# An extra block of small Vector, Scalar and Tensor engine operations at the end of the node-table phase, with results that feed nothing

A Trainium2 kernel in Tile, reviewed for correctness before it was run.

## The reference

~~~python
import numpy as np
import jax
import jax.numpy as jnp
def _softmax(x, axis=-1):
    return jax.nn.softmax(x, axis=axis)
def _gelu(x):
    return jax.nn.gelu(x, approximate=True)
def _silu(x):
    return jax.nn.silu(x)
def _sigmoid(x):
    return jax.nn.sigmoid(x)
def _layernorm(x, axis=-1, eps=1e-05):
    m = jnp.mean(x, axis=axis, keepdims=True)
    v = jnp.var(x, axis=axis, keepdims=True)
    return (x - m) / jnp.sqrt(v + eps)
def _scatter_add(tgt, idx, src, axis=0):
    return tgt.at[idx].add(src)
def _segment_sum(src, seg, n):
    return jax.ops.segment_sum(src, seg, n)
kernel_name = 'mk_gnn_preln_d1_gnn_r8_d8cb73'
def setup_inputs(seed: int=0):
    np.random.seed(seed)
    _w = jnp.asarray
    def _rec_inputs():
        import jax
        import jax.numpy as jnp
        _gk = jax.random.key(seed)
        x = -0.0001006 + 1 * jax.random.normal(jax.random.fold_in(_gk, 1), (12500, 48), jnp.float32)
        src = jax.random.randint(jax.random.fold_in(_gk, 2), (400000,), 0, 12500, jnp.int32)
        dst = jnp.minimum((12500 * jax.random.uniform(jax.random.fold_in(_gk, 3), (400000,)) ** 2.0).astype(jnp.int32), 99999)
        _o = jnp.argsort(dst, stable=True)
        src = src[_o]
        dst = dst[_o]
        edge_attr_32 = 0.000189758 + 1.00013 * jax.random.normal(jax.random.fold_in(_gk, 11), (400000, 32), jnp.float32)
        return (x, src, dst, edge_attr_32)
    x, src, dst, edge_attr_32 = _rec_inputs()
    def _L0_gnn_setup():
        import jax, jax.numpy as jnp
        import numpy as np
        N_NODES = 12500
        key = jax.random.key(seed)
        k1, k2, k3, k4, k5, k6 = jax.random.split(key, 6)
        node_dim, edge_dim, hidden = (48, 32, 128)
        E = 200000
        x = jax.random.normal(k1, (N_NODES, node_dim), dtype=jnp.float32)
        edge_index = jax.random.randint(k2, (2, E), 0, N_NODES, dtype=jnp.int64)
        edge_attr = jax.random.normal(k3, (E, edge_dim), dtype=jnp.float32)
        in_dim = 2 * node_dim + edge_dim
        s1 = 1.0 / np.sqrt(in_dim)
        s2 = 1.0 / np.sqrt(hidden)
        W1 = jax.random.uniform(k4, (in_dim, hidden), minval=-s1, maxval=s1, dtype=jnp.float32)
        b1 = jax.random.uniform(k5, (hidden,), minval=-s1, maxval=s1, dtype=jnp.float32)
        W2 = jax.random.uniform(k6, (hidden, node_dim), minval=-s2, maxval=s2, dtype=jnp.float32)
        b2 = jnp.zeros((node_dim,), dtype=jnp.float32)
        return {'x': x, 'edge_index': edge_index, 'edge_attr': edge_attr, 'W1': W1, 'b1': b1, 'W2': W2, 'b2': b2}
    _L0_gnn_all = _L0_gnn_setup()
    _L0_gnn_in = {k: v for k, v in _L0_gnn_all.items() if k in ('W1', 'b1', 'W2', 'b2')}
    del _L0_gnn_all
    return {'x': x, 'src': src, 'dst': dst, 'edge_attr_32': edge_attr_32, 'L0_gnn_W1': _L0_gnn_in['W1'], 'L0_gnn_b1': _L0_gnn_in['b1'], 'L0_gnn_W2': _L0_gnn_in['W2'], 'L0_gnn_b2': _L0_gnn_in['b2']}
def reference(x, src, dst, edge_attr_32, L0_gnn_W1, L0_gnn_b1, L0_gnn_W2, L0_gnn_b2):
    import jax
    import jax.numpy as jnp
    def _L0_gnn_ref(x, edge_index, edge_attr, W1, b1, W2, b2):
        import jax, jax.numpy as jnp
        import numpy as np
        N_NODES = 12500
        src, dst = (edge_index[0], edge_index[1])
        x_i = x[dst]
        x_j = x[src]
        tmp = jnp.concatenate([x_i, x_j, edge_attr], axis=1)
        h = jax.nn.relu(tmp @ W1 + b1)
        msg = h @ W2 + b2
        out = jax.ops.segment_sum(msg, dst, num_segments=N_NODES)
        return out
    edge_index = jnp.stack([src, dst])
    h = jnp.maximum(_layernorm(x, axis=-1), 0.0)
    x = x + _L0_gnn_ref(h, edge_index, edge_attr_32, L0_gnn_W1, L0_gnn_b1, L0_gnn_W2, L0_gnn_b2)
    return x
_drawn_inputs = setup_inputs
def setup_inputs(seed=0):
    import zlib
    import numpy as np
    out = dict(_drawn_inputs(seed))
    spreads = {'L0_gnn_b2': (0.0, 0.1)}
    factors = {}
    for name, (base, spread) in spreads.items():
        noise = np.random.default_rng([zlib.crc32(name.encode()), seed]).standard_normal(out[name].shape)
        drawn = base * np.exp(spread * noise) if base else spread * noise
        out[name] = jnp.asarray(drawn.astype(out[name].dtype))
    for name, factor in factors.items():
        out[name] = (out[name] * factor).astype(out[name].dtype)
    return out
~~~

## The kernel before

This version passed the check below.

~~~python
from contextlib import ExitStack
import concourse.bass as bass
import concourse.tile as tile
from concourse import mybir
from concourse.masks import make_identity
from concourse._compat import with_exitstack
F32 = mybir.dt.float32
I32 = mybir.dt.int32
AF = mybir.ActivationFunctionType
ALU = mybir.AluOpType
AX = mybir.AxisListType
PSUM = bass.MemoryType.PSUM
DRAM = bass.MemoryType.DRAM
P = 128
N, D, DE, HID, E = 12500, 48, 32, 128, 400000
NR = 98
NPAD = P * NR
ROWS = 99 * P
NT = E // P
T = 8
CE = T * P
NCH = (NT + T - 1) // T
BUFS = 8
W = 80
GQ = 12
OFF = -(NCH - 3) % GQ
L = 1024
FAR = L - W
END_L = 4 * W
MID = FAR / 2
BLK = 512
STORE = 2
NOUT = NPAD + L
PIECES = 8
PIECE = NOUT // PIECES
FIRST = 8 * T
HALF = (W - 1) / 2
K = W + DE
I16 = mybir.dt.int16
U8 = mybir.dt.uint8
BF16 = mybir.dt.bfloat16
COLS = 1
END = NT // T
PARTS = (
    (True, 0, 19, 1),
    (True, 19, 20, 20),
    (True, 39, 20, 40),
    (True, 59, 16, 60),
    (False, 75, 16, 76),
    (False, 91, 16, 92),
    (False, 107, 16, 108),
    (False, 123, 16, 124),
    (False, 139, 16, 140),
)
PART = sum(n for _, _, n, _ in PARTS)
BASE = 156
DVE_PARTS = sum(dve for dve, *_ in PARTS)
BT0 = 16512
SEG0 = 130720
SEG_SIZE = 8 * L
SEG, NEXT, SEG2 = 160, 161, 162
PLACE0 = 163
WIDTH = 164
SLOTS = (NCH + 2 + P - 1) // P
MOST = 32
def tiles_of(first, part):
    n = (END - first) * part // P
    return [first + (P * (j + 1) + part - 1) // part - 1 for j in range(n)]
BYCOLS = tiles_of(COLS, PART)
TURNED = {c: [j for j, of in enumerate(BYCOLS) if of == c] for c in set(BYCOLS)}
def turned_at(c):
    return ((), (T - 1,), (T // 2 - 1, T - 1))[len(TURNED.get(c, ()))]
def gathered_at(c):
    return [t for t in range(min(T, NT - c * T)) if t not in turned_at(c)]
EPS = 1e-5
G = 5
GTPI = 125
GNIT = NT // GTPI
GNACC = 4
def node_tables(nc, tc, keep, bt, x, ident, w1, b1, tab_a, tab_b, loads, most, check, rest):
    slices = [(0, 8), (8, 16), (24, 20), (44, 20), (64, 20), (84, 14)]
    ns = len(slices)
    x_v = x.rearrange("(p r) d -> p r d", p=P)
    tb_v = tab_b[:NPAD, :].rearrange("(p r) h -> p r h", p=P)
    ta_v = tab_a[:NPAD, :].rearrange("(p r) h -> p r h", p=P)
    with ExitStack() as es:
        node = es.enter_context(tc.tile_pool(name="node", bufs=3))
        tabs = es.enter_context(tc.tile_pool(name="tabs", bufs=2))
        ps_t = es.enter_context(tc.tile_pool(name="ps_t", bufs=3, space=PSUM))
        ps_n = es.enter_context(tc.tile_pool(name="ps_n", bufs=3, space=PSUM))
        ps_s = es.enter_context(tc.tile_pool(name="ps_s", bufs=1, space=PSUM))
        es.enter_context(tc.manual_schedule())
        eps = keep.tile([P, 1], F32, name="eps")
        nc.vector.memset(eps, EPS)
        wb = keep.tile([2 * D, 2, HID], F32, name="wb")
        wa = keep.tile([2 * D + 1, 2, HID], F32, name="wa")
        nc.vector.memset(wb, 0.0)
        nc.vector.memset(wa, 0.0)
        xs = []
        for j, (r0, rb) in enumerate(slices):
            t = keep.tile([P, rb, D], F32, name=f"xs{j}")
            nc.sync.dma_start(t, x_v[:, r0 : r0 + rb, :])
            xs.append(t)
        for k in range(2):
            nc.scalar.dma_start(wb[k * D : (k + 1) * D, k, :], w1[D : 2 * D, :])
        for k in range(2):
            nc.scalar.dma_start(wa[k * D : (k + 1) * D, k, :], w1[:D, :])
            nc.scalar.dma_start(wa[2 * D :, k, :], b1.rearrange("(o h) -> o h", o=1))
        first = keep.tile([P, 1], F32, name="first")
        nc.scalar.activation(first, eps, AF.Sqrt)
        hts = []
        for j, (r0, rb) in enumerate(slices):
            ht = keep.tile([2 * D + 1, rb // 2, P], F32, name=f"ht{j}")
            nc.gpsimd.memset(ht[2 * D :, :, :], 1.0)
            hts.append(ht)
        loads()
        each = ps_s.tile([P, 2, NR], F32, name="each")
        total, rstd = each[:, 0, :], each[:, 1, :]
        sqs = {}
        def centre(j):
            r0, rb = slices[j]
            h = xs[j]
            of = total[:, r0 : r0 + rb]
            nc.vector.tensor_reduce(of, h, AX.X, ALU.add)
            nc.vector.scalar_tensor_tensor(
                h, of.unsqueeze(2).to_broadcast([P, rb, D]), -1.0 / D, h,
                op0=ALU.mult, op1=ALU.add,
            )
            sqs[j] = node.tile([P, rb, D], F32, name="sq")
            nc.scalar.activation(sqs[j], h, AF.Square)
        def scale(j):
            r0, rb = slices[j]
            h = xs[j]
            of = rstd[:, r0 : r0 + rb]
            var = node.tile([P, rb], F32, name="var")
            nc.vector.tensor_reduce(var, sqs.pop(j), AX.X, ALU.add)
            std = node.tile([P, rb], F32, name="std")
            nc.scalar.activation(std, var, AF.Sqrt, bias=eps, scale=1.0 / D)
            nc.vector.reciprocal(of, std)
            nc.vector.tensor_mul(h, h, of.unsqueeze(2).to_broadcast([P, rb, D]))
        def turn(j):
            rb = slices[j][1]
            h = xs[j]
            for g in range(0, rb // 2, 4):
                n = min(4, rb // 2 - g)
                p_t = ps_t.tile([2 * D, 4, P], F32, name="p_t")
                for q in range(n):
                    nc.tensor.transpose(
                        p_t[:, q, :],
                        h[:, 2 * (g + q) : 2 * (g + q) + 2, :].rearrange("p r d -> p (r d)"),
                        ident,
                    )
                nc.scalar.activation(hts[j][: 2 * D, g : g + n, :], p_t[:, :n, :], AF.Relu)
        def table(j, wt, tv, dve):
            r0, rb = slices[j]
            rows = wt.shape[0]
            t = tabs.tile([P, rb, HID], F32, name="tab")
            for g in range(0, rb // 2, 2):
                n = min(2, rb // 2 - g)
                p_n = ps_n.tile([P, 2, 2 * HID], F32, name="p_n")
                for q in range(n):
                    nc.tensor.matmul(
                        p_n[:, q, :], hts[j][:rows, g + q, :],
                        wt.rearrange("k a h -> k (a h)"), start=True, stop=True,
                    )
                to = t[:, 2 * g : 2 * (g + n), :].rearrange("p r h -> p (r h)")
                of = p_n[:, :n, :].rearrange("p q h -> p (q h)")
                if dve and g % 4:
                    nc.vector.tensor_copy(to, of)
                else:
                    nc.scalar.copy(to, of)
            nc.sync.dma_start(tv[:, r0 : r0 + rb, :], t)
        def turned(j):
            r0, rb = slices[j]
            bt_v = bt.rearrange("h (p r) -> h p r", r=NR)
            for g in range(0, rb // 2, 4):
                n = min(4, rb // 2 - g)
                for k in range(2):
                    p_n = ps_n.tile([P, 2, 2 * HID], F32, name="p_n")
                    of = p_n.rearrange("h a b -> h (a b)")[:, : n * P]
                    nc.tensor.matmul(
                        of, wb[:, k, :],
                        hts[j][: 2 * D, g : g + n, :].rearrange("k q p -> k (q p)"),
                        start=True, stop=True,
                    )
                    r = r0 + 2 * g + k
                    to = bt_v[:, :, r : r + 2 * n - 1 : 2].rearrange("h p q -> h q p")
                    of = of.rearrange("h (q p) -> h q p", p=P)
                    if k:
                        nc.vector.tensor_copy(to, of)
                    else:
                        nc.scalar.copy(to, of)
        for i in range(ns + 3):
            if i < ns:
                centre(i)
            if 0 <= i - 1 < ns:
                scale(i - 1)
            if 0 <= i - 2 < ns:
                turn(i - 2)
            if i == ns + 1:
                most()
            if i == ns + 2:
                check()
            if 0 <= i - 3 < ns:
                table(i - 3, wb, tb_v, i >= ns)
        for j in range(ns):
            turned(j)
        for j in range(ns):
            table(j, wa, ta_v, True)
        rest()
def windows(nc, tc, gp, bt, ident, idx, x_t, tab_a, tab_b, dst, edge_t, w1, w2s, b2s, out_t):
    srci, rel, bw, wrow, last, ones = idx
    with ExitStack() as es:
        seg = es.enter_context(tc.tile_pool(name="segs", bufs=1))
        segs = [seg.tile([P, 2, L], F32, name=f"seg{k}") for k in range(2)]
        one = es.enter_context(tc.tile_pool(name="wone", bufs=1))
        ld = es.enter_context(tc.tile_pool(name="ld", bufs=3))
        gtp = es.enter_context(tc.tile_pool(name="gtp", bufs=5))
        wp = es.enter_context(tc.tile_pool(name="wp", bufs=3))
        ps_p = es.enter_context(tc.tile_pool(name="ps_p", bufs=2, space=PSUM))
        ps_g = es.enter_context(tc.tile_pool(name="ps_g", bufs=2, space=PSUM))
        ps_f = es.enter_context(tc.tile_pool(name="ps_f", bufs=1, space=PSUM))
        xp = es.enter_context(tc.tile_pool(name="xp", bufs=2))
        ps_w = es.enter_context(tc.tile_pool(name="ps_w", bufs=1, space=PSUM))
        wnum = ps_w.tile([P, W], F32, name="wnum")
        nc.vector.tensor_scalar_add(wnum, wrow, -HALF)
        bt8 = bt.bitcast(U8)
        for _, _, n, at in PARTS:
            nc.vector.tensor_scalar(
                last[:, :, at : at + n], last[:, :, at : at + n], 4, BT0,
                op0=ALU.mult, op1=ALU.add,
            )
        rows_at = slice(BASE, BASE + 1)
        nc.vector.tensor_scalar(
            last[:, :, rows_at], last[:, :, rows_at], 4 * HID, None, op0=ALU.mult
        )
        taba8 = tab_a.rearrange("n h -> (n h)").bitcast(U8)
        place = PARTS[0][3] - 1
        for a, b in ((place, SEG2), (NEXT, SEG)):
            nc.vector.tensor_tensor(
                last[:, :, a : a + 1], last[:, :, a : a + 1], last[:, :, b : b + 1],
                op=ALU.subtract,
            )
        at_place = slice(place, place + 1)
        nc.vector.scalar_tensor_tensor(
            last[:, :, at_place], last[:, :, at_place], 4.0, last[:, :, PLACE0 : PLACE0 + 1],
            op0=ALU.mult, op1=ALU.add,
        )
        for seg in segs:
            nc.vector.memset(seg, 0.0)
        rhss = []
        for k in range(3):
            rhs = one.tile([P, HID], F32, name=f"rhs{k}")
            nc.sync.dma_start(rhs[W:K, :], w1[2 * D :, :])
            rhss.append(rhs)
        st = {}
        gts = {}
        def group(c):
            return divmod(c + OFF, GQ)
        def begin(g):
            return max(0, g * GQ - OFF)
        def numbers(c, at, n, engine):
            got = []
            for k in range(0, n, MOST):
                got += nc.values_load_multi_w_load_instructions(
                    last[c % P : c % P + 1, c // P, at + k : at + min(k + MOST, n)],
                    engines=[engine], min_val=0, max_val=1 << 23,
                    skip_runtime_bounds_check_because="numbers of nodes, and what is made of them",
                )[1]
            return got
        def node(n):
            return n.with_bounds(min_val=0, max_val=N - 1)
        regs = {}
        def load(c, part):
            dve, first, n, at = PARTS[part]
            n = max(0, min(n, len(BYCOLS) * P - ((c - COLS) * PART + first))) if c >= COLS else 0
            engine = mybir.EngineType.DVE if dve else mybir.EngineType.Activation
            if part == 0 and 2 <= c < NCH + 2:
                base, *nodes = numbers(c, at - 1, n + 1, engine)
                st[c - 2]["base"] = base
            else:
                nodes = numbers(c, at, n, engine) if n else []
            regs[c, part] = nodes
        def columns(c, part):
            dve, first, _, _ = PARTS[part]
            copy = nc.vector.tensor_copy if dve else nc.scalar.copy
            for k, at in enumerate(regs.pop((c, part), [])):
                of, e = divmod((c - COLS) * PART + first + k, P)
                if of not in gts:
                    gts[of] = gtp.tile([HID, P], F32, name="gt")
                at = at.with_bounds(
                    min_val=BT0, max_val=BT0 + 4 * (N - 1), guaranteed_mod_val=0, out_of_modulus=4
                ) - BT0
                done = copy(gts[of][:, e : e + 1], bt8[:, bass.ds(at, 4)].bitcast(F32))
                if dve:
                    mark(done, 0.06)
        marks, spans = [], {}
        def mark(ins, us):
            marks.append((ins, us))
        def paced(c, j, of):
            span = spans.get(c - BUFS + 1)
            if j == 0 or not span:
                return None
            upto = sum(us for _, us in span) * j / of
            for ins, us in span:
                upto -= us
                if upto <= 0:
                    return ins
            return None
        def prepare(c):
            n = min(T, NT - c * T)
            at = c * CE
            base, = numbers(c, BASE, 1, mybir.EngineType.SP)
            rhs = rhss[c % 3]
            base = base.with_bounds(min_val=0, max_val=4 * HID * (N - 1))
            nc.sync.dma_start(
                rhs.bitcast(U8)[:W, :],
                taba8[bass.ds(base, 4 * HID * W)].rearrange("(w h) -> w h", w=W),
            )
            lhs = ld.tile([P, CE], F32, name="lhs")
            nc.sync.dma_start(lhs[W:K, : n * P], edge_t[:, at : at + n * P])
            row = ld.tile([W, CE], I16, name="row")
            nc.sync.dma_start(
                row[:, : n * P],
                dst[at : at + n * P].rearrange("(o e) -> o e", o=1).to_broadcast([W, n * P]),
            )
            st[c] = dict(n=n)
            gb = gp.tile([P, T, HID], F32, name="gb")
            fetched = gathered_at(c)
            for j, t in enumerate(fetched):
                fetch = nc.gpsimd.indirect_dma_start(
                    out=gb[:, t, :], out_offset=None, in_=tab_b[:, :],
                    in_offset=bass.IndirectOffsetOnAxis(
                        ap=srci[:, c * T + t : c * T + t + 1], axis=0
                    ),
                )
                behind = paced(c, j, len(fetched))
                if behind is not None:
                    tc.add_manual_dep(
                        fetch.ins, behind.ins.name,
                        mybir.DependencyInfo(
                            mybir.DependencyClass.Sync, mybir.DependencyReason.DATA
                        ),
                        reason="fetches are spread over a chunk",
                    )
            mark(nc.vector.tensor_scalar(
                lhs[:W, : n * P], row[:, : n * P], bw[:, c : c + 1], None, op0=ALU.is_equal,
            ), 0.8)
            load(c, 0)
            columns(c, 0)
            hot = wp.tile([P, T, W], F32, name="hot")
            mark(nc.vector.tensor_tensor(
                hot[:, :n, :], wnum.unsqueeze(1).to_broadcast([P, n, W]),
                rel[:, c * T : c * T + n].unsqueeze(2).to_broadcast([P, n, W]), op=ALU.is_equal,
            ), 0.85)
            st[c].update(rhs=rhs, lhs=lhs, gb=gb, hot=hot)
        def before(c):
            s = st[c]
            n = s["n"]
            pre = ps_p.tile([P, T, HID], F32, name="pre")
            for t in range(n):
                nc.tensor.matmul(
                    pre[:, t, :], s["lhs"][:K, t * P : (t + 1) * P], s["rhs"][:K, :],
                    start=True, stop=t not in turned_at(c),
                )
            s["pre"] = pre
        def turned(c):
            for t, j in zip(turned_at(c), TURNED.get(c, ())):
                nc.tensor.matmul(st[c]["pre"][:, t, :], gts.pop(j), ident, start=False, stop=True)
        def apart(c, x, by_cols):
            n = st[c]["n"]
            if not turned_at(c):
                return None if by_cols else x[:, :n, :]
            if len(turned_at(c)) == 1:
                return x[:, n - 1 : n, :] if by_cols else x[:, : n - 1, :]
            x, last_of = x.rearrange("p (b t) h -> p b t h", b=2), T // 2 - 1
            return x[:, :, last_of, :] if by_cols else x[:, :, :last_of, :]
        def gathered(c):
            s = st[c]
            s["h"] = h = wp.tile([P, T, HID], F32, name="hid")
            mark(nc.vector.tensor_add(apart(c, h, False), apart(c, s["pre"], False), apart(c, s["gb"], False)), 1.0)
            spans[c], marks[:] = list(marks), []
        def hidden(c):
            s = st[c]
            of = apart(c, s["h"], False)
            mark(nc.vector.tensor_scalar(of, of, 0.0, None, op0=ALU.max), 0.55)
            if turned_at(c):
                nc.vector.tensor_scalar(
                    apart(c, s["h"], True), apart(c, s["pre"], True), 0.0, None, op0=ALU.max
                )
        def fold(c):
            s = st[c]
            n = s["n"]
            p_g = ps_g.tile([HID, 2, W], F32, name="p_g")
            for t in range(n):
                nc.tensor.matmul(
                    p_g[:, 0, :], s["h"][:, t, :], s["hot"][:, t, :], start=t == 0, stop=t == n - 1
                )
            high = s["hot"].bitcast(BF16)
            for t in range(n):
                nc.tensor.matmul(
                    p_g[:, 1, :], ones, high[:, t, 1::2], start=t == 0, stop=t == n - 1
                )
            s["p_g"] = p_g
        def add(c):
            s = st.pop(c)
            k = group(c)[0] % 2
            of = SEG0 + k * SEG_SIZE
            at = s["base"].with_bounds(
                min_val=of, max_val=of + 4 * FAR, guaranteed_mod_val=0, out_of_modulus=4
            ) - of
            to = segs[k].bitcast(U8)[:, :, bass.ds(at, 4 * W)].bitcast(F32)
            mark(nc.vector.tensor_add(to, to, s["p_g"]), 0.25)
        xs = {}
        def segment_load(g):
            first, = numbers(begin(g), SEG, 1, mybir.EngineType.SP)
            xs[g] = xp.tile([D, L], F32, name="xseg")
            n = L if begin(g + 1) < NCH else END_L
            nc.sync.dma_start(xs[g][:, :n], x_t[:, bass.ds(node(first), n)])
        def segment_next(g):
            old, new = segs[g % 2], segs[(g + 1) % 2]
            if g > 0:
                for k in range(2):
                    nc.vector.memset(new[:, k, W:], 0.0)
            of, = numbers(begin(g), NEXT, 1, mybir.EngineType.DVE)
            nc.vector.tensor_copy(
                new[:, :, :W], old[:, :, bass.ds(of.with_bounds(min_val=0, max_val=FAR), W)]
            )
        def segment_sum(g, k, n):
            seg, s = segs[g % 2], slice(k * BLK, k * BLK + n)
            p_f = ps_f.tile([D, BLK], F32, name="p_f")
            nc.tensor.matmul(p_f[:, :n], w2s, seg[:, 0, s], start=True, stop=False)
            nc.tensor.matmul(p_f[:, :n], b2s[:1, :], seg[:1, 1, s], start=False, stop=True)
            nc.vector.tensor_add(xs[g][:, s], xs[g][:, s], p_f[:, :n])
        def segment_store(g, n):
            first, = numbers(begin(g), SEG, 1, mybir.EngineType.SP)
            nc.sync.dma_start(out_t[:, bass.ds(node(first), n)], xs.pop(g)[:, :n])
        with tc.manual_schedule():
            for c in range(NCH + 2):
                if c < NCH:
                    prepare(c)
                if c >= NCH:
                    load(c, 0)
                    columns(c, 0)
                load(c, 1)
                columns(c, 1)
                if 0 <= c - 1 < NCH:
                    before(c - 1)
                if 0 <= c - 2 < NCH:
                    fold(c - 2)
                if 0 <= c - 1 < NCH:
                    turned(c - 1)
                g, k = group(c - 2)
                if k == GQ - 3 or c == NCH - 1:
                    segment_load(g)
                if g > 0 and k < L // BLK:
                    segment_sum(g - 1, k, BLK)
                if g > 0 and k == STORE:
                    segment_store(g - 1, L)
                if 0 <= c - 1 < NCH:
                    gathered(c - 1)
                load(c, 2)
                columns(c, 2)
                if 0 <= c - 1 < NCH:
                    hidden(c - 1)
                load(c, 3)
                if 0 <= c - 2 < NCH:
                    add(c - 2)
                    if k == GQ - 1:
                        segment_next(g)
                columns(c, 3)
                for part in range(DVE_PARTS, len(PARTS)):
                    load(c, part)
                    columns(c, part)
                if c == NCH + 1:
                    segment_sum(g, 0, END_L)
                    segment_store(g, END_L)
                if c < PIECES:
                    s = slice(c * PIECE, (c + 1) * PIECE)
                    nc.sync.dma_start(out_t[:, s], x_t[:, s])
def general(nc, tc, bt, ident, x_t, tab_a, tab_b, src_it, dst_it, dst, edge_t, w1, w2s, b2s,
            accs, out_t):
    with ExitStack() as es:
        one = es.enter_context(tc.tile_pool(name="gone", bufs=1))
        idxp = es.enter_context(tc.tile_pool(name="gidx", bufs=2))
        chp = es.enter_context(tc.tile_pool(name="gch", bufs=2))
        gp = es.enter_context(tc.tile_pool(name="gg", bufs=3))
        wp = es.enter_context(tc.tile_pool(name="gw", bufs=2))
        ps_p = es.enter_context(tc.tile_pool(name="g_p", bufs=2, space=PSUM))
        ps_g = es.enter_context(tc.tile_pool(name="g_g", bufs=1, space=PSUM))
        ps_m = es.enter_context(tc.tile_pool(name="g_m", bufs=1, space=PSUM))
        before = one.tile([P, P], F32, name="before")
        nc.gpsimd.memset(before, 1.0)
        nc.gpsimd.affine_select(
            out=before, in_=before, pattern=[[-1, P]], base=0, channel_multiplier=1,
            compare_op=ALU.is_gt, fill=0.0,
        )
        acc = bt[:D, :]
        nc.sync.dma_start(acc, x_t[:, :NPAD])
        spare = one.tile([P, 1], F32, name="spare")
        nc.gpsimd.iota(spare, pattern=[[0, 1]], base=NPAD, channel_multiplier=1,
                       allow_small_or_imprecise_dtypes=True)
        w1e = one.tile([DE, HID], F32, name="w1e")
        nc.scalar.dma_start(w1e, w1[2 * D :, :])
        zeros = one.tile([P, ROWS // P * D], F32, name="zeros")
        nc.gpsimd.memset(zeros, 0.0)
        for k in range(GNACC):
            nc.scalar.dma_start(accs[k].rearrange("(p r) d -> p (r d)", p=P), zeros)
        with tc.For_i(0, GNIT, 1) as it:
            srci = idxp.tile([P, GTPI], I32, name="gsrci")
            nc.sync.dma_start(srci, src_it[bass.ds(it * P, P), :])
            dsti = idxp.tile([P, GTPI], I32, name="gdsti")
            nc.sync.dma_start(dsti, dst_it[bass.ds(it * P, P), :])
            to_spare = idxp.tile([P, GTPI], F32, name="to_spare")
            nc.vector.tensor_scalar(to_spare, dsti, -1.0, spare, op0=ALU.mult, op1=ALU.add)
            for g in range(GTPI // G):
                at = it * (GTPI * P) + g * G * P
                edges = chp.tile([DE, G * P], F32, name="gedges")
                nc.sync.dma_start(edges, edge_t[:, bass.ds(at, G * P)])
                rows = chp.tile([P, G, P], I32, name="grows")
                nc.sync.dma_start(
                    rows.rearrange("p t e -> p (t e)"),
                    dst[bass.ds(at, G * P)].rearrange("(o e) -> o e", o=1).to_broadcast([P, G * P]),
                )
                cols = slice(g * G, (g + 1) * G)
                ga = gp.tile([P, G, HID], F32, name="gga")
                gb = gp.tile([P, G, HID], F32, name="ggb")
                for t in range(G):
                    for to, tab, idx in ((ga, tab_a, dsti), (gb, tab_b, srci)):
                        nc.gpsimd.indirect_dma_start(
                            out=to[:, t, :], out_offset=None, in_=tab[:, :],
                            in_offset=bass.IndirectOffsetOnAxis(
                                ap=idx[:, g * G + t : g * G + t + 1], axis=0
                            ),
                        )
                same = wp.tile([P, G, P], F32, name="same")
                nc.vector.tensor_tensor(
                    same, rows, dsti[:, cols].unsqueeze(2).to_broadcast([P, G, P]),
                    op=ALU.is_equal,
                )
                again = wp.tile([P, G, P], F32, name="again")
                nc.vector.tensor_mul(again, same, before.unsqueeze(1).to_broadcast([P, G, P]))
                dup = wp.tile([P, G], F32, name="dup")
                nc.vector.tensor_reduce(dup, again, AX.X, ALU.max)
                nc.vector.tensor_mul(dup, dup, to_spare[:, cols])
                dest = wp.tile([P, G], I32, name="dest")
                nc.vector.tensor_tensor(dest, dup, dsti[:, cols], op=ALU.add)
                pre = ps_p.tile([P, G, HID], F32, name="gpre")
                for t in range(G):
                    nc.tensor.matmul(
                        pre[:, t, :], edges[:, t * P : (t + 1) * P], w1e, start=True, stop=True
                    )
                h = wp.tile([P, G, HID], F32, name="ghid")
                nc.vector.tensor_add(h, pre, ga)
                nc.vector.tensor_add(h, h, gb)
                nc.scalar.activation(h, h, AF.Relu)
                p_g = ps_g.tile([HID, G, P], F32, name="gp_g")
                for t in range(G):
                    nc.tensor.matmul(p_g[:, t, :], h[:, t, :], same[:, t, :], start=True, stop=True)
                agg = wp.tile([HID, G, P], F32, name="gagg")
                nc.scalar.copy(agg, p_g)
                p_m = ps_m.tile([P, G, D], F32, name="gp_m")
                for t in range(G):
                    nc.tensor.matmul(p_m[:, t, :], agg[:, t, :], w2s, start=True, stop=False)
                    nc.tensor.matmul(p_m[:, t, :], same[:, t, :], b2s, start=False, stop=True)
                msg = wp.tile([P, G, D], F32, name="gmsg")
                nc.scalar.copy(msg, p_m)
                for t in range(G):
                    nc.gpsimd.indirect_dma_start(
                        out=accs[(g * G + t) % GNACC][:, :],
                        out_offset=bass.IndirectOffsetOnAxis(ap=dest[:, t : t + 1], axis=0),
                        in_=msg[:, t, :], in_offset=None, compute_op=ALU.add,
                    )
        to_v = acc.rearrange("d (p r) -> d p r", p=P)
        with tc.tile_pool(name="gfin", bufs=1) as fin, tc.tile_pool(
            name="g_f", bufs=1, space=PSUM
        ) as ps_f:
            for r0 in range(0, NR, 14):
                s = slice(r0, r0 + 14)
                got = []
                for k in range(GNACC):
                    a = fin.tile([P, 14, D], F32, name=f"a{k}")
                    nc.sync.dma_start(
                        a, accs[k][:NPAD, :].rearrange("(p r) d -> p r d", p=P)[:, s, :]
                    )
                    got.append(a)
                nc.vector.tensor_add(got[0], got[0], got[1])
                nc.vector.tensor_add(got[2], got[2], got[3])
                nc.vector.tensor_add(got[0], got[0], got[2])
                for r in range(14):
                    p_f = ps_f.tile([D, P], F32, name="p_f")
                    nc.tensor.transpose(p_f, got[0][:, r, :], ident)
                    nc.vector.tensor_add(to_v[:, :, r0 + r], to_v[:, :, r0 + r], p_f)
            nc.sync.dma_start(out_t[:, :NPAD], acc)
@with_exitstack
def tile_gnn_preln(
    ctx: ExitStack,
    tc: tile.TileContext,
    x: bass.AP,
    x_t: bass.AP,
    src_cols: bass.AP,
    dst_cols: bass.AP,
    src_it: bass.AP,
    dst_it: bass.AP,
    src_last: bass.AP,
    dst16: bass.AP,
    dst: bass.AP,
    first_f: bass.AP,
    places: bass.AP,
    edge_t: bass.AP,
    w1: bass.AP,
    b1: bass.AP,
    w2: bass.AP,
    b2: bass.AP,
    out_t: bass.AP,
):
    nc = tc.nc
    first = ctx.enter_context(tc.tile_pool(name="first", bufs=1))
    bt = first.tile([HID, NPAD], F32, name="bt")
    const = ctx.enter_context(tc.tile_pool(name="const", bufs=1))
    dram = ctx.enter_context(tc.tile_pool(name="dram", bufs=1, space=DRAM))
    tab_a = dram.tile([ROWS, HID], F32, name="tab_a")
    tab_b = dram.tile([NPAD, HID], F32, name="tab_b")
    accs = [dram.tile([ROWS, D], F32, name=f"acc{k}") for k in range(GNACC)]
    ident = const.tile([P, P], F32, name="ident")
    make_identity(nc, ident)
    w2s = const.tile([HID, D], F32, name="w2s")
    b2s = const.tile([P, D], F32, name="b2s")
    zrow = const.tile([P, HID], F32, name="zrow")
    nc.gpsimd.memset(zrow, 0.0)
    wrow = const.tile([P, W], F32, name="wrow")
    nc.gpsimd.iota(wrow, pattern=[[1, W]], base=0, channel_multiplier=0,
                   allow_small_or_imprecise_dtypes=True)
    wcol = const.tile([P, 1], F32, name="wcol")
    nc.gpsimd.iota(wcol, pattern=[[0, 1]], base=0, channel_multiplier=1,
                   allow_small_or_imprecise_dtypes=True)
    srci = const.tile([P, NT], I32, name="srci")
    rel = const.tile([P, NT], F32, name="rel")
    bw = const.tile([W, NCH], F32, name="bw")
    flag = const.tile([1, 1], I32, name="flag")
    last = const.tile([P, SLOTS, WIDTH], I32, name="last")
    ones = const.tile([P, P], BF16, name="ones")
    nc.gpsimd.memset(ones, 0.0)
    nc.gpsimd.memset(ones[:, :1], 1.0)
    gp = ctx.enter_context(tc.tile_pool(name="gp", bufs=BUFS))
    with tc.tile_pool(name="keep", bufs=1) as keep, tc.tile_pool(
        name="ps_c", bufs=1, space=PSUM
    ) as ps_c:
        def loads():
            nc.sync.dma_start(dsts, dst_cols)
            nc.sync.dma_start(b0f, first_f.rearrange("(o c) -> o c", o=1).to_broadcast([P, NCH]))
            nc.sync.dma_start(far, places)
            nc.sync.dma_start(srci[:, :FIRST], src_cols[:, :FIRST])
            nc.sync.dma_start(last, src_last)
            nc.sync.dma_start(tab_a[NPAD:, :], zrow)
            nc.gpsimd.tensor_scalar_add(b0f, b0f, HALF)
            full = NT // T
            nc.gpsimd.tensor_tensor(
                rel[:, : full * T].rearrange("p (c t) -> p c t", t=T),
                dsts[:, : full * T].rearrange("p (c t) -> p c t", t=T),
                b0f[:, :full].unsqueeze(2).to_broadcast([P, full, T]), op=ALU.subtract,
            )
            if NT > full * T:
                nc.gpsimd.tensor_tensor(
                    rel[:, full * T :], dsts[:, full * T :],
                    b0f[:, full:].to_broadcast([P, NT - full * T]), op=ALU.subtract,
                )
            nc.gpsimd.tensor_tensor(dsts, rel, rel, op=ALU.mult)
            nc.gpsimd.tensor_tensor(off[:, :2, :], far[:, 1:3, :], far[:, :2, :], op=ALU.subtract)
            nc.gpsimd.tensor_tensor(off[:, 2, :], off[:, 0, :], off[:, 1, :], op=ALU.add)
            nc.gpsimd.tensor_tensor(off[:, 3, :], off[:, 0, :], far[:, 3, :], op=ALU.add)
            nc.gpsimd.tensor_scalar_add(off, off, -MID)
            nc.gpsimd.tensor_tensor(far, off, off, op=ALU.mult)
            spare = keep.tile([P, D], F32, name="spare")
            nc.gpsimd.indirect_dma_start(
                out=spare, out_offset=None, in_=x[:, :],
                in_offset=bass.IndirectOffsetOnAxis(ap=srci[:, :1], axis=0),
            )
        def rest():
            nc.sync.dma_start(w2s, w2)
            nc.sync.dma_start(b2s, b2.rearrange("(o d) -> o d", o=1).to_broadcast([P, D]))
            nc.sync.dma_start(srci[:, FIRST:], src_cols[:, FIRST:])
        furthest = keep.tile([P, 1], F32, name="furthest")
        widest = keep.tile([P, 1], F32, name="widest")
        far = keep.tile([P, 4, SLOTS], F32, name="far")
        off = keep.tile([P, 4, SLOTS], F32, name="off")
        def most():
            nc.vector.tensor_reduce(furthest, dsts, AX.X, ALU.max)
            nc.vector.tensor_reduce(
                widest, far.rearrange("p k c -> p (k c)"), AX.X, ALU.max
            )
            nc.vector.tensor_scalar(furthest, furthest, HALF * HALF, None, op0=ALU.is_gt)
            nc.vector.tensor_scalar(widest, widest, MID * MID, None, op0=ALU.is_gt)
            nc.vector.tensor_tensor(furthest, furthest, widest, op=ALU.max)
        def check():
            p_c = ps_c.tile([1, P], F32, name="p_c")
            nc.tensor.transpose(p_c, furthest, ident)
            out_of = keep.tile([1, 1], F32, name="out_of")
            nc.vector.tensor_reduce(out_of, p_c, AX.X, ALU.max)
            nc.vector.tensor_scalar(flag, out_of, 0.5, None, op0=ALU.is_gt)
            nc.vector.tensor_scalar_add(wcol, wcol, -HALF)
            nc.vector.tensor_scalar(bw, b0f[:W, :], wcol[:W, :], None, op0=ALU.add)
        dsts = keep.tile([P, NT], F32, name="dsts")
        b0f = keep.tile([P, NCH], F32, name="b0f")
        node_tables(nc, tc, keep, bt, x, ident, w1, b1, tab_a, tab_b, loads, most, check, rest)
    outside = nc.values_load(flag[:1, :1], min_val=0, max_val=1)
    with tc.If(outside == 0) as cmp:
        windows(nc, tc, gp, bt, ident, (srci, rel, bw, wrow, last, ones), x_t, tab_a, tab_b, dst16, edge_t,
                w1, w2s, b2s, out_t)
    with cmp.Else():
        general(nc, tc, bt, ident, x_t, tab_a, tab_b, src_it, dst_it, dst, edge_t, w1, w2s, b2s,
                accs, out_t)
def kernel(x, src, dst, edge_attr_32, L0_gnn_W1, L0_gnn_b1, L0_gnn_W2, L0_gnn_b2):
    import numpy as np
    import concourse.bacc as bacc
    from concourse.bass_utils import run_bass_kernel_spmd
    src, dst = np.asarray(src), np.asarray(dst)
    def by_lane(idx):
        a = idx.reshape(GNIT, GTPI, P).transpose(0, 2, 1)
        return np.ascontiguousarray(a).reshape(GNIT * P, GTPI)
    by_tile = src.reshape(NT, P)
    numbers = np.zeros((SLOTS * P, WIDTH), np.int32)
    first = dst[::CE]
    of = (np.arange(NCH) + OFF) // GQ
    seg = first[np.maximum(of * GQ - OFF, 0)]
    nxt = first[np.minimum(of * GQ - OFF + GQ, NCH - 1)]
    numbers[2 : NCH + 2, PARTS[0][3] - 1] = first
    numbers[2 : NCH + 2, SEG2] = seg
    numbers[2 : NCH + 2, PLACE0] = SEG0 + of % 2 * SEG_SIZE
    numbers[:NCH, BASE] = first
    numbers[:NCH, SEG] = seg
    numbers[:NCH, NEXT] = nxt
    cols = by_tile[[c * T + turned_at(c)[TURNED[c].index(j)] for j, c in enumerate(BYCOLS)]].reshape(-1)
    cols = np.pad(cols, (0, -len(cols) % PART)).reshape(-1, PART)
    for _, k, n, at in PARTS:
        numbers[COLS : COLS + len(cols), at : at + n] = cols[:, k : k + n]
    last = np.ascontiguousarray(numbers.reshape(SLOTS, P, WIDTH).transpose(1, 0, 2))
    arrays = {
        "x": np.pad(np.asarray(x), ((0, NPAD - N), (0, 0))),
        "x_t": np.pad(np.ascontiguousarray(np.asarray(x).T), ((0, 0), (0, NOUT - N))),
        "src_cols": np.ascontiguousarray(src.reshape(NT, P).T),
        "dst_cols": np.ascontiguousarray(dst.reshape(NT, P).T.astype(np.float32)),
        "src_it": by_lane(src),
        "dst_it": by_lane(dst),
        "src_last": last,
        "dst16": dst.astype(np.int16),
        "dst": dst,
        "first_f": np.ascontiguousarray(dst[::CE].astype(np.float32)),
        "places": np.ascontiguousarray(
            np.pad(
                np.stack([seg, first, nxt, np.where(of == of[-1], L - END_L, 0)]),
                ((0, 0), (0, SLOTS * P - NCH)), mode="edge",
            ).astype(np.float32).reshape(4, P, SLOTS).transpose(1, 0, 2)
        ),
        "edge_t": np.ascontiguousarray(np.asarray(edge_attr_32).T),
        "w1": np.asarray(L0_gnn_W1),
        "b1": np.asarray(L0_gnn_b1),
        "w2": np.asarray(L0_gnn_W2),
        "b2": np.asarray(L0_gnn_b2),
    }
    nc = bacc.Bacc("TRN2", target_bir_lowering=False, num_devices=1)
    args = [
        nc.dram_tensor(f"in_{k}", a.shape, mybir.dt.from_np(a.dtype), kind="ExternalInput").ap()
        for k, a in arrays.items()
    ]
    args.append(nc.dram_tensor("out_x", (D, NOUT), F32, kind="ExternalOutput").ap())
    with tile.TileContext(nc) as tc:
        tile_gnn_preln(tc, *args)
    r = run_bass_kernel_spmd(nc, [{f"in_{k}": a for k, a in arrays.items()}], core_ids=[0])
    return np.ascontiguousarray(r.results[0]["out_x"][:, :N].T)
~~~

## The change

The change adds a helper `unused()` to `node_tables`, run once after the last `table(j, wa, ta_v, True)`. It issues short runs of candidate instructions on the normalised rows in `xs[0]`: two-bit-mask `tensor_scalar` selects, one-column copies into and out of PSUM, one- and two-column fp32 and bf16 matmuls, and 128-wide matmul turns beside `transpose`. Their individual costs can then be read from the run. The results go to scratch tiles, so the kernel's output stays as it was.

~~~diff
--- before.py
+++ after.py
@@ -189,8 +189,55 @@
                     if k:
                         nc.vector.tensor_copy(to, of)
                     else:
                         nc.scalar.copy(to, of)
+        def unused():
+            bits = keep.tile([P, 2], I32, name="bits")
+            nc.vector.memset(bits[:, :1], 0)
+            nc.vector.memset(bits[:, 1:], -1)
+            ones16 = keep.tile([P, P], BF16, name="ones16")
+            nc.vector.tensor_copy(ones16, ident)
+            two = keep.tile([P, 16], I32, name="two")
+            of = xs[0].rearrange("p r d -> p (r d)")
+            bits_of = of.bitcast(I32)
+            for k in range(6):
+                nc.vector.tensor_scalar(
+                    two[:, 2 * k : 2 * k + 2], bits, bits_of[:, 5 * k : 5 * k + 1],
+                    bits_of[:, 200 - 7 * k : 201 - 7 * k], op0=ALU.bitwise_and, op1=ALU.bitwise_xor,
+                )
+            p_n = ps_n.tile([P, 2, 2 * HID], F32, name="p_n")
+            flat = p_n.rearrange("p a b -> p (a b)")
+            for k in range(6):
+                nc.vector.tensor_copy(flat[:, k : k + 1], of[:, 5 * k : 5 * k + 1])
+            one = keep.tile([P, 48], F32, name="one")
+            for k in range(8):
+                nc.scalar.copy(flat[:, 8 + k : 9 + k], of[:, 5 * k : 5 * k + 1])
+            for k in range(8):
+                nc.scalar.copy(one[:, k : k + 1], of[:, 5 * k : 5 * k + 1])
+            for k in range(8):
+                nc.scalar.copy(one[:, 16 + k : 17 + k], flat[:, 8 + k : 9 + k])
+            p_n = ps_n.tile([P, 2, 2 * HID], F32, name="p_n")
+            flat = p_n.rearrange("p a b -> p (a b)")
+            for k in range(8):
+                nc.tensor.matmul(flat[:, k : k + 1], ident, of[:, 5 * k : 5 * k + 1], start=True, stop=True)
+            for k in range(8):
+                nc.tensor.matmul(
+                    flat[:, 16 + 2 * k : 18 + 2 * k], ident, of[:, 5 * k : 5 * k + 58 : 57],
+                    start=True, stop=True,
+                )
+            halves = keep.tile([P, 384], BF16, name="halves")
+            nc.vector.tensor_copy(halves, of[:, :384])
+            for k in range(8):
+                nc.tensor.matmul(
+                    flat[:, 40 + 2 * k : 42 + 2 * k], ones16, halves[:, 5 * k : 5 * k + 58 : 57],
+                    start=True, stop=True,
+                )
+            p_n = ps_n.tile([P, 2, 2 * HID], F32, name="p_n")
+            flat = p_n.rearrange("p a b -> p (a b)")
+            for k in range(4):
+                nc.tensor.matmul(flat[:, k * P : (k + 1) * P], of[:, k : k + P], ident, start=True, stop=True)
+            for k in range(4):
+                nc.tensor.transpose(flat[:, k * P : (k + 1) * P], of[:, k : k + P], ident)
         for i in range(ns + 3):
             if i < ns:
                 centre(i)
             if 0 <= i - 1 < ns:
@@ -206,8 +253,9 @@
         for j in range(ns):
             turned(j)
         for j in range(ns):
             table(j, wa, ta_v, True)
+        unused()
         rest()
 def windows(nc, tc, gp, bt, ident, idx, x_t, tab_a, tab_b, dst, edge_t, w1, w2s, b2s, out_t):
     srci, rel, bw, wrow, last, ones = idx
     with ExitStack() as es:
~~~

## The check

The check is the build for the chip, then a run in the instruction-level simulator with its race detector on. The run must end, and the outputs must be finite and agree with the reference within bounds. The ways it can end:

A. it passes
B. a data race: two accesses to the same memory (SBUF, PSUM or DRAM) that nothing orders, a PSUM bank conflict among them
C. a semaphore race: a wait that different increments can meet, or an increment or clear that is not ordered with a wait and can change what the wait sees
D. deadlock or hang: instructions wait on each other for ever, whether the build finds the cycle, the simulator stops, or the run times out
E. NaN or inf turns up in an output or on the way
F. wrong values: finite, but they differ from the reference by more than the check allows
G. a read of memory that was never written or still holds another tile's data, or an access out of bounds
H. the build refuses the kernel: no space, an operand or instruction that the hardware rules do not allow, or a check of the builder such as low-precision accumulation
I. the chip stops the program with an error

## The review, before the run

**Data path to the output.** `unused()` writes only `bits`, `ones16`, `two`, `one`, `halves` and three fresh `p_n` tiles. None of them is read by `rest()`, `windows` or `general`. It reads `xs[0]` and `ident` and writes neither. Output values can therefore change only through a build failure, a stop during the run or a synchronisation fault.

**SBUF space (the phase with the most in use).** Per partition, rounded to 32 bytes:
- `bt` 50176, `const` about 31264, `gp` 8 × 4096 = 32768.
- `keep` about 60512, `node` 3 × 4032 = 12096, `tabs` 2 × 10240 = 20480.
- Sum about 207296 of about 212,800 (about 208 KiB, the usable size in the Trainium skill's "SBUF — State Buffer").
- New tiles: 32 + 256 + 64 + 192 + 768 = 1312, giving about 208608. It fits with over 4 KB left.

**PSUM space and slots.** `[P, 2, 2 * HID]` is 512 fp32, one bank, and has the same shape and tag as the existing `p_n`. The banks stay at 3 + 3 + 1 + 1 = 8. The three new tiles rotate through `bufs=3` in code order. Each release depends only on accesses earlier in the code, so no cycle over slots forms.

**Engines on one bank.** The first `p_n` is written by Vector (columns 0–5) and Scalar (columns 8–15), and Scalar then reads columns 8–15. Tile orders accesses of different engines to one bank of a tile, and the copy-back has a tracked dependency on the writes. The second and third `p_n` are touched by Tensor alone. The transposes overwrite the four matmul outputs, but on the same in-order engine.

**PSUM accumulation state.** Every new matmul has `start=True, stop=True`. No group stays open in a bank, so clearing the bank's bits costs nothing. The kernel already puts several `start=True` outputs in one bank in `before`.

**Indices.** `of` has 8 × 48 = 384 columns.
- Single columns go to 5·7 = 35. The second scalars run from 200 down to 165.
- The slice `5 * k : 5 * k + 58 : 57` gives exactly two columns, at most 35 and 92.
- `of[:, k : k + P]` ends at 131, and `halves` takes all 384.
- Outputs end at column 32 for the fp32 pairs, 56 for the bf16 pairs and 512 for the turns. Shapes match in each case.

**Uninitialised reads.** Both columns of `bits` are set before use. `one` and `two` have unwritten columns, but nothing reads them. Only the written columns 8–15 of `flat` are read. `xs[0]` was loaded in full and scaled in place. Its padded rows are 0 and use sqrt(eps), so they are finite.

**Dtypes and alignment.** PSUM outputs are all fp32. The bf16 matmul has both operands in bf16. `halves[:, 5 * k ...]` starts on a 2-byte boundary, which is the element size. All operands start at partition 0, so no two inputs differ in quadrant. There are no GpSimd accesses to PSUM and no DMAs.

**Semaphores and ordering.** No manual semaphore is added. The block sits inside `manual_schedule`, like its neighbours. `rest()` follows with independent DMAs, and `keep` closes only after all accessors.

**Least trusted place.** The `tensor_scalar` with `op0=ALU.bitwise_and, op1=ALU.bitwise_xor` takes two `[P, 1]` int32 pointer scalars from `bits_of`. Earlier pointer scalars in this kernel are fp32. A builder or simulator that insists on fp32 scalars would stop here. The Trainium skill's "DVE: scalar operands, raw-bit mode, write accounting and state across instructions" says 4-byte pointer scalars reach the lane as raw bits in this mode and that two pointer scalars must share a dtype. Both are int32, as are input and output, so the hardware rules allow it. `memset(bits[:, 1:], -1)` on int32 is ordinary, and the results stay in an int32 tile, so arbitrary bit patterns are not taken for NaN floats.

Chances: A 89%, B 1.5%, C 0.5%, D 1%, E 1%, F 0.5%, G 1%, H 5%, I 0.5%.

Forecast: A

## The result

The version passed the check. It also gave the right result on a Trainium2 chip.

## An earlier try

An earlier version of this change produced NaN or inf:

~~~text
NonfiniteError: xs0_129 has 1 nan elements, 0.390625%
~~~

From that version to this one:

~~~diff
--- before.py
+++ after.py
@@ -214,7 +214,7 @@
             for k in range(8):
                 nc.scalar.copy(one[:, k : k + 1], of[:, 5 * k : 5 * k + 1])
             for k in range(8):
-                nc.scalar.copy(one[:, 16 + k : 17 + k], flat[:, k : k + 1])
+                nc.scalar.copy(one[:, 16 + k : 17 + k], flat[:, 8 + k : 9 + k])
             p_n = ps_n.tile([P, 2, 2 * HID], F32, name="p_n")
             flat = p_n.rearrange("p a b -> p (a b)")
             for k in range(8):
@@ -224,7 +224,8 @@
                     flat[:, 16 + 2 * k : 18 + 2 * k], ident, of[:, 5 * k : 5 * k + 58 : 57],
                     start=True, stop=True,
                 )
-            halves = of.bitcast(BF16)
+            halves = keep.tile([P, 384], BF16, name="halves")
+            nc.vector.tensor_copy(halves, of[:, :384])
             for k in range(8):
                 nc.tensor.matmul(
                     flat[:, 40 + 2 * k : 42 + 2 * k], ones16, halves[:, 5 * k : 5 * k + 58 : 57],
~~~

## Which parts matter

Each of these was run through the same check:

- the change without its part at lines 210 to 210 (from `rest()`) of the kernel before: passed the check

## Why

The output is safe because nothing downstream reads the scratch tiles. From outside itself, `unused()` reads only `xs[0]` and `ident`, and it writes tiles made inside itself. What could fail the check is a stop inside the block: a non-finite operand, an unwritten read, an unordered pair, a deadlock over slots or a build refusal. The check passed with the block called. It also passed with the call left out, so the rest of the kernel passes without the block.

**The bf16 operand.** This place decides between the passing version and the earlier try, whose message was `xs0_129 has 1 nan elements, 0.390625%`. One in 0.390625% is one in 256, which is a `[128, 2]` read.
- Two kinds of instruction read `xs[0]` in that shape: the fp32 pair matmul, and, in the earlier try, the bf16 pair matmul over `halves = of.bitcast(BF16)`. The fp32 pair read is unchanged and now passes, so the bf16 view is the source.
- `5 * k` and `5 * k + 57` differ in parity. Each bf16 pair therefore takes one column of high halves and one of low halves. The kernel's own `high[:, t, 1::2]` shows that odd positions are the high ones.
- A low half is mantissa bits. Read as bf16, its eight exponent bits are all ones in about 1 of 256 cases if the bits look random. That gives about 128 / 256 = 0.5 non-finite values per matmul, and about 4 over the eight.
- The version reviewed converts values with `nc.vector.tensor_copy(halves, of[:, :384])`. Normalised rows stay finite under conversion, and all 384 columns are written. The matmuls wait for that copy through `halves`.

**The read back from PSUM.** Vector writes columns 0–5 (`range(6)`) and Scalar writes columns 8–15. The reads are `flat[:, 8 + k : 9 + k]`, all written by Scalar itself. The earlier `flat[:, k : k + 1]` with `range(8)` also read columns 6 and 7, which nothing in this tile writes. The printed message does not come from there: it names `xs0_129`, not a `p_n` tile, and a one-column read has 128 elements, of which one NaN would be 0.78%. Scalar and Tensor run separately, so Tensor may simply have reached its bad operand first. Both lines changed together, so a run with only that read wrong is not shown.

**One bank, two engines.** Vector and Scalar write the first `p_n` at disjoint columns. Tile orders accesses to one bank of a tile, so they do not overlap. The other two `p_n` tiles belong to Tensor alone.

**Accumulation.** Every new matmul is `start=True, stop=True`. Clearing the bank's bits harms nothing, because no open group would continue there.

**Raw bits.** `two` and `bits` are int32, and so are both scalars cut from `bits_of`. The pass shows that the builder and simulator accept int32 pointer scalars with the bitwise operations. Giving the same scalars an fp32 view, or mixing the two dtypes, is not run.

**Space.** The new tiles need 1312 bytes per partition, and the build accepted them.

The evidence does not settle whether the scratch results are correct. Nothing compares them with a reference. Why columns 6 and 7 were not reported first is also open.

## On a chip

A simulator pass leaves open whether the chip accepts the same instructions and whether Vector and Scalar really stay apart in the shared PSUM bank, where "PSUM — Partial Sum Buffer" of the Trainium skill says a collision ends the run with an error status. The chip result shows the instructions accepted and the kernel's output right in that run. It says nothing of the values in `one`, `two` or the last `p_n` tiles, which never leave the core.

## The review in hindsight

The forecast was right. One step closed a place that the earlier try had wrong: "Only the written columns 8–15 of `flat` are read". For the other place, "`halves` takes all 384" shows that the new tile is written in full, but the remark that both operands of the bf16 matmul are bf16 held in the earlier try as well.

The numerics of `halves` were closed too briefly. The review argued that `xs[0]` is finite, but never said that `halves` comes from a value conversion and not from a view of the same bytes. That distinction decides whether finite fp32 rows give finite bf16 operands. The review did apply the idea to `two`, whose arbitrary bit patterns stay in an int32 tile.

There is also one small error of fact. The review says of `xs[0]` that "Its padded rows are 0". With row `p * 98 + r` and `r` below 8, the last row in `xs[0]` is 127 × 98 + 7 = 12453, which is below 12500. This slice holds no padded rows. The conclusion that it is finite stands.

The place named as least trusted, the int32 pointer scalars, proved harmless.

## What to carry to other kernels

Code whose results go nowhere can still fail the check, because its operands are examined for NaN like any others. When a change takes a narrower view of fp32 data with `bitcast`, count which positions are low halves: finite fp32 values can give NaN there, while a `tensor_copy` into a bf16 tile converts values. When a loop reads a tile back, compare its count and offset with each write loop, as with `range(6)` against `range(8)`. The count and the percentage in a NaN message together give the operand's element count, which can help to single out the instruction.
